# Two cross-attention layers with linear attention and an expert mixture between

A Trainium2 kernel in raw Bass, and a series of changes to it. Each change is traced through the code, then its result is given.

The kernel is written per engine in one block, and every order between engines is a semaphore count. Keys and values are projected in four passes of seven chunks, the keys split into three bf16 parts, and stored to DRAM scratch; most passes run beside the attention heads through `x_bank`. Each attention layer walks 16 heads in 14 groups of seven key tiles: the tensor engine makes scores in `bank[0]` to `bank[3]`, the scalar engine takes Exp, and values accumulate in `bank[4]`, while the maxima of later heads come from `bank[6]` and `bank[7]`. After the heads, numerators and denominators are gathered, divided by the vector engine and projected by `wo`. Linear attention and an eight-expert mixture run between the two attention layers, and the large weights of linear attention and of both mixtures share `region_w`.

## The inputs

The reference program's inputs, by name, type and shape:

~~~text
x: float32 [1, 128, 256]
ctx_512: float32 [1, 12544, 128]
L0_xattn_Wq: float32 [256, 256]
L0_xattn_bq: float32 [256]
L0_xattn_Wk: float32 [128, 256]
L0_xattn_bk: float32 [256]
L0_xattn_Wv: float32 [128, 256]
L0_xattn_bv: float32 [256]
L0_xattn_Wo: float32 [256, 256]
L0_xattn_bo: float32 [256]
L0_attn_Wq: float32 [256, 1024]
L0_attn_Wk: float32 [256, 1024]
L0_attn_Wv: float32 [256, 1024]
L0_attn_Wo: float32 [1024, 256]
L0_attn_bo: float32 [256]
L0_ffn_ln_gamma: float32 [256]
L0_ffn_ln_beta: float32 [256]
L0_ffn_gate_w: float32 [8, 256]
L0_ffn_w1: float32 [8, 512, 256]
L0_ffn_w2: float32 [8, 256, 512]
L1_xattn_Wq: float32 [256, 256]
L1_xattn_Wkv: float32 [512, 128]
L1_xattn_Wo: float32 [256, 256]
L1_attn_Wq: float32 [256, 256]
L1_attn_Wk: float32 [256, 256]
L1_attn_Wv: float32 [256, 256]
L1_attn_Wu: float32 [256, 256]
L1_attn_Wo: float32 [256, 256]
L1_ffn_Wg: float32 [16, 256]
L1_ffn_We_gate: float32 [16, 128, 256]
L1_ffn_We_up: float32 [16, 128, 256]
L1_ffn_We_down: float32 [16, 256, 128]
L1_ffn_Ws_gate: float32 [512, 256]
L1_ffn_Ws_up: float32 [512, 256]
L1_ffn_Ws_down: float32 [256, 512]
L1_ffn_Wsg: float32 [1, 256]
~~~

## The kernel

This version passes the check below. Parts that the changes do not touch are left out, as marked.

~~~python
from contextlib import ExitStack
import concourse.bass as bass
import numpy as np
from concourse import mybir
F32 = mybir.dt.float32
BF16 = mybir.dt.bfloat16
ALU = mybir.AluOpType
ACT = mybir.ActivationFunctionType
AX = mybir.AxisListType
P = 128
D = 256
DC = D // P
CD = 128
KEYS = 12544
HEADS = 16
HD = D // HEADS
VW = HD + 1
TILES = KEYS // P
CHUNK = 1792
CHUNKS = KEYS // CHUNK
CT = CHUNK // P
UNIT = 448
UNITS = KEYS // UNIT
UPC = CHUNK // UNIT
GT = 7
GROUPS = TILES // GT
FIRST = CHUNKS + 1
GPC = CT // GT
GH = 8
BATCHES = 4
REST_SLOTS = 2
PREP = (("K", 0, 1), ("K", 1, 3), ("K", 2, 5), ("K", 3, 7), ("V", 0, 9), ("V", 1, 10), ("V", 2, 11), ("V", 3, 13))
FIRST_PREP = (("K", 0), ("K", 1), ("V", 0), ("K", 2), ("V", 1), ("K", 3), ("V", 2), ("V", 3))
V_TILES = ((0, 3), (3, 6), (6, 10), (10, 14))
V_BEFORE_MAX = 3
HALF_READ = 3
K_AT = {j: n for kind, n, j in PREP if kind == "K"}
V_AT = {j: n for kind, n, j in PREP if kind == "V"}
MAX_AHEAD = 6
EARLY = -(-MAX_AHEAD // UPC)
STACK = 6 * HD
QPART = (0, 0, 0, 1, 1, 2)
KROWS = ((0, 3), (48, 2), (80, 1))
SROWS = STACK + 3
LH, LD = 16, 64
LEPS = 1e-3
E0, F0 = 8, 512
E1, F1 = 16, 128
FS = 512
SLOTS1 = E1 + FS // F1
EPP = SLOTS1 // (GH // 2)
LN_EPS = 1e-5
_CONSTS = {"ident": P, "causal": P, "numsel": 2 * P - HD, "densel": 2 * P - HD, "blockdiag": P,
# ... lines 54 to 63 left out
    def put(name, a):
        lo, hi = _const_at(name)
        out[:, lo:hi] = a
# ... lines 67 to 78 left out
def program(nc, a, out):
    ctx = ExitStack()
    with ctx:
        def sb(name, shape, dt=F32):
            return ctx.enter_context(nc.sbuf_tensor(name, shape, dt))
        sems = {}
        def sem(name):
            if name not in sems:
                sems[name] = ctx.enter_context(nc.semaphore(name))
            return sems[name]
        k_scratch = nc.dram_tensor("k_scratch", [2, HEADS, 3, HD, KEYS], BF16, kind="Internal").ap()
        v_scratch = nc.dram_tensor("v_scratch", [2 * HEADS, P, TILES * VW], F32, kind="Internal").ap()
        q_scratch = nc.dram_tensor("q_scratch", [2, 3, D, P], BF16, kind="Internal").ap()
        consts = sb("consts", [P, sum(_CONSTS.values())])
        def const(name):
            lo, hi = _const_at(name)
            return consts[:, lo:hi]
# ... lines 96 to 113 left out
        attnT = sb("attnT", [P, DC, P])
        rden = sb("rden", [P, DC, P])
        qf = sb("qf", [P, DC, P])
        qr = sb("qr", [P, DC, P])
        qp = sb("qp", [P, DC, 3, P], BF16)
        qstack = sb("qstack", [P, HEADS, P], BF16)
        maxima = sb("maxima", [P, 2, UNITS])
        negmax = sb("negmax", [P, 2, 1])
        negrest = sb("negrest", [P, 2, 1])
        gates = sb("gates", [P, 7, E1])
        negparts = sb("negparts", [P, 2, 3], BF16)
        unity = sb("unity", [P, 1])
        identb = sb("identb", [P, P], BF16)
        region_k = sb("region_k", [P, 2 * KEYS], BF16)
        kstack = region_k[:, :].rearrange("p (b k) -> p b k", b=2)
        as_f = region_k[:, :].bitcast(F32)
        h0T = as_f[:, KEYS - 32 * P:KEYS].rearrange("p (f n) -> p f n", f=32)
        region_w = sb("region_w", [P, 16384])
        lin_w = region_w[:, 0:DC * 3072].rearrange("p (k n) -> p k n", k=DC)
        lin_wo = region_w[:, 6144:8192].rearrange("p (f c) -> p f c", f=8)
        w2 = region_w[:, 0:32 * D].rearrange("p (f c) -> p f c", f=32)
        w1 = region_w[:, 8192:16384].rearrange("p (k n) -> p k n", k=DC)
        we_in = region_w[:, 0:DC * 2 * 20 * P].rearrange("p (k s f) -> p k s f", k=DC, s=2)
        we_out = region_w[:, 10240:10240 + 20 * D].rearrange("p (e c) -> p e c", e=20)
        o_heads = sb("o_heads", [P, HEADS, P])
        PARTS = CHUNK * 3 // 2
        VRING = GH * CT * VW
# ... lines 141 to 163 left out
        o2 = linq[:, 4:6, :].rearrange("p a b -> p (a b)")
        o2sq = linq[:, 6:8, :].rearrange("p a b -> p (a b)")
        o2T = link[:, 0:2, :]
        h1T = vbuf[:, :, :].rearrange("p a b -> p (a b)")[:, 0:20 * P].rearrange("p (e n) -> p e n", e=20)
        acc = link[:, 0:8, :].rearrange("p a b -> p (a b)").rearrange("p (s c) -> p s c", s=4)
        silu_g = probs[:, :, 0:4 * P]
        psum = ctx.enter_context(nc.psum_tensor("psum", [P, 8, 512], F32))
        bank = [psum[:, b, :] for b in range(8)]
        s_slots = [psum[:, 0:2, :].rearrange("p a b -> p (a b)"), psum[:, 2:4, :].rearrange("p a b -> p (a b)")]
        o_bank = bank[4]
        x_bank = bank[5]
        a_banks = [bank[6], bank[7]]
        block = ctx.enter_context(nc.Block())
        KREST_AHEAD, VBATCH_AHEAD = 2, BATCHES
        REDUCED_AHEAD = 2
        SPLIT_AHEAD = REST_SLOTS
        STORED_K, STORED_V = 16 * GH, 16
        def prep_use(p, c):
            return FIRST // 2 + CHUNKS * p + c - FIRST
        def halves(eng, layer, pair):
            for half in range(2):
                p = (2 * layer + half + 1) % 4
                some = lambda c: c if p else None
                first = half * (GH // 2)
                with eng.Fori(first, first + GH // 2 - 1) as i:
                    c = 2 * (i - first) + p % 2
                    pair(i, False, p, (some(c), some(c + 1)))
                pair(first + GH // 2 - 1, half == 1, p, (None if p % 2 else some(CHUNKS - 1), None))
        def batch_tiles(m):
            return range(*V_TILES[m])
        def once(eng, name, *pairs):
            for dst, src in pairs:
                eng.dma_start(dst, src).then_inc(sem(name), 16)
            return 16 * len(pairs)
        on_all = lambda v: v.rearrange("(a n) -> a n", a=1).broadcast_to([P, v.shape[0]])
        def vcols(buf, t):
            return vbuf[:, buf, t * VW:t * VW + 32]
# ... lines 201 to 207 left out
        def _(sp):
# ... lines 209 to 211 left out
            def load_ctx(c, buf, half):
                at = half * (CHUNK // 2)
                sp.dma_start(ctx_buf[buf][:, at:at + CHUNK // 2],
                             a["ctxT"][:, bass.ds(c * CHUNK + at, CHUNK // 2)])\
                    .then_inc(sem(f"ctx_loaded{buf}_{half}"), 16)
# ... lines 217 to 222 left out
            def store_v(p, c, g, buf):
                sp.wait_ge(sem("v_batch_done"), VBATCH_AHEAD + BATCHES * (g + 1))
                sp.dma_start(v_scratch[GH * p:GH * (p + 1), :, bass.ds(c * CT * VW, CT * VW)]
                             .rearrange("h p n -> p h n"),
# ... lines 227 to 245 left out
            def after_chunk(p, c, g, buf, ahead=None):
                if ahead is not None:
                    sp.wait_ge(sem("v_in_psum"), BATCHES * (g + 1))
                    for half in range(2):
                        load_ctx(c + ahead, buf, half)
# ... lines 251 to 259 left out
            def load_k(layer, h, buf, c):
                stack(sp, layer, h, buf, slice(c * CHUNK, (c + 1) * CHUNK), f"k_loaded{buf}_{c}")
            def load_v(layer, h, buf):
                sp.dma_start(vbuf[:, buf, 0:TILES * VW],
                             v_scratch[bass.ds(layer * HEADS + h, 1)].rearrange("a p n -> p (a n)"))\
                    .then_inc(sem(f"v_loaded{buf}"), 16)
            def load_ones(buf):
                sp.dma_start(kstack[STACK:SROWS, buf, :], a["ones"]).then_inc(sem(f"ones_loaded{buf}"), 16)
            def second_stack_start(layer):
                for c in range(EARLY):
                    load_k(layer, 1, 1, c)
# ... lines 271 to 279 left out
            def attention_loads(layer):
# ... lines 281 to 304 left out
                def head(h, par, more, p, c, new_piece, extra=None):
                    g = CHUNKS * (p or 0) + c if p else None
                    for cc in range(CHUNKS):
# ... lines 308 to 314 left out
                        if p and cc == 5 and not (isinstance(c, int) and c == CHUNKS - 1):
                            sp.wait_ge(sem("v_in_psum"), BATCHES * g + HALF_READ)
                            load_ctx(c + 1, 0, 0)
                        if extra and cc == 5:
                            extra()
                    if p:
                        if not (isinstance(c, int) and c == CHUNKS - 1):
                            sp.wait_ge(sem("v_in_psum"), BATCHES * (g + 1))
                            load_ctx(c + 1, 0, 1)
                        store_v(p, c, g, 0)
                    if more:
                        sp.wait_ge(sem("head_done"), base + h + 1)
                        if new_piece:
                            sp.wait_ge(sem("v_stored0"), STORED_V * (prep_use(new_piece, CHUNKS) + 1))
# ... lines 329 to 334 left out
                        def lin_in():
                            cols = bass.ds(n * (3072 // 4), 3072 // 4)
                            once(sp, "lin_weights_loaded",
                                 (lin_w[:, :, cols], a["lin_w"].rearrange("(k p) n -> p k n", p=P)[:, :, cols]))
                        def lin_out():
                            once(sp, "lin_weights_loaded",
                                 (lin_wo[:, bass.ds(2 * n, 2), :],
                                  a["lin_wo"].rearrange("(f p) c -> p f c", p=P)[:, bass.ds(2 * n, 2), :]))
# ... lines 343 to 347 left out
                        def experts_out():
                            once(sp, "experts_loaded",
                                 (we_out[:, bass.ds(n * EPP, EPP), :],
                                  a["we_out"].rearrange("(e p) c -> p e c", p=P)[:, bass.ds(n * EPP, EPP), :]))
# ... lines 352 to 372 left out
                            sp.wait_ge(sem(f"ctx_loaded0_{part}"), 16 * (prep_use(3, CHUNKS) + 1))
                        once(sp, "lin2_weights_loaded",
                             (w_q2, a["w_q2"].rearrange("(k p) n -> p k n", p=P)),
                             (w_o2, a["w_o2"].rearrange("(k p) n -> p k n", p=P)))
            attention_loads(0)
            sp.wait_ge(sem("head_done"), HEADS)
            load_ones(0)
            for c in range(CHUNKS):
                load_k(1, 0, 0, c)
            second_stack_start(1)
            w2_rows = a["w2"].rearrange("(f p) c -> p f c", p=P)
            sp.wait_ge(sem("lin_v_in_psum"), 2)
            once(sp, "w2_loaded", (w2[:, 0:24, :], w2_rows[:, 0:24, :]))
            sp.wait_ge(sem("block_out"), 2)
            once(sp, "w2_loaded", (w2[:, 24:32, :], w2_rows[:, 24:32, :]))
            for h in range(2):
                load_v(1, h, h)
            sp.wait_ge(sem("h0_in_psum"), E0)
            for half in range(2):
                load_ctx(0, 0, half)
            sp.wait_ge(sem("expert_in_psum"), E0)
            load_ones(1)
            stack_q(1)
            attention_loads(1)
            sp.wait_ge(sem("out_ready"), 1)
            sp.dma_start(out, xs[:, 6, :]).then_inc(sem("out_stored"), 16)
            sp.wait_ge(sem("out_stored"), 16)
        @block.tensor
        def _(pe):
            mm, tr = pe.matmul, pe.transpose
            def transpose_xhat(k, src, slot, b):
                for c in range(DC):
                    ins = tr(bank[b][:, c * P:(c + 1) * P], src[:, c * P:(c + 1) * P], ident)
                ins.then_inc(sem("xhatT_in_psum"), 1)
# ... lines 407 to 413 left out
            def k_unit(p, buf, n, b):
                mm(b[:, 0:UNIT], wk[:, p * P:(p + 1) * P], ctx_buf[buf][:, n * UNIT:(n + 1) * UNIT],
                   start=True, stop=True).then_inc(sem("k_in_psum"), 1)
# ... lines 417 to 421 left out
            def max_matmul(n, a_, qh, keys):
                pe.wait_ge(sem("unit_reduced"), REDUCED_AHEAD + n - 1)
                mm(a_banks[a_ % 2][:, 0:UNIT], qstack[0:STACK, bass.ds(qh, 1), :], keys, start=True, stop=True)\
                    .then_inc(sem("unit_in_psum"), 1)
# ... lines 426 to 430 left out
            def first_prep(c, use, buf, stack=True, p=0):
                for kind, n in FIRST_PREP:
# ... lines 433 to 437 left out
                    else:
                        if stack and n == BATCHES - 1:
                            first_stack_units(c - 2, buf, use - 1)
                        pe.wait_ge(sem("v_batch_done"), BATCHES * c + n + 1)
                        v_batch(p, buf, n, bank[2 + n])
            first_prep(0, 0, 0, stack=False)
# ... lines 444 to 465 left out
            def attention(layer):
# ... lines 467 to 473 left out
                def max_row(h, par):
                    pe.wait_ge(sem("negmax_split"), base + h + 1)
                    tr(x_bank[96:99, 0:P // 2].bitcast(BF16), negparts[:, par, :], identb[:, :])\
                        .then_inc(sem("negmax_in_psum"), 1)
                def prep_beside(p, c, j):
                    g = CHUNKS * p + c
                    for at, (kind, n, beside) in enumerate(PREP):
                        if beside != j:
                            continue
                        if kind == "K" and n % 2 == 0:
                            pe.wait_ge(sem(f"ctx_loaded0_{n // 2}"), 16 * (prep_use(p, c) + 1))
                        if at == 0:
                            pe.wait_ge(sem("v_batch_done"), VBATCH_AHEAD + BATCHES * g)
                        elif PREP[at - 1][0] == "K":
                            pe.wait_ge(sem("k_rest_done"), KREST_AHEAD + UPC * g + PREP[at - 1][1] + 1)
                        else:
                            pe.wait_ge(sem("v_batch_done"), VBATCH_AHEAD + BATCHES * g + PREP[at - 1][1] + 1)
                        if kind == "K":
                            k_unit(p, 0, n, x_bank)
                        else:
                            v_batch(p, 0, n, x_bank)
                def scores(h, par, j):
                    if j == 0:
                        pe.wait_ge(sem("qstack_max_ready"), base + h + 1)
                        pe.wait_ge(sem(f"ones_loaded{par}"), 16 * (layer + 1))
                    for t in range(GT):
# ... lines 500 to 503 left out
                def values(h, par, j, loads):
                    pe.wait_ge(sem("exp_done"), (base + h) * GROUPS + j + 1)
                    if j == 0:
                        pe.wait_ge(sem("o_copied"), base + h + 1)
                        pe.wait_ge(sem(f"v_loaded{par}"), 16 * (layer * (HEADS // 2) + loads + 1))
                        pe.wait_ge(sem("vbuf_padded"), layer + 1)
                    for t in range(GT):
                        tile, g = j * GT + t, (j * GT + t) % 4
                        ins = mm(o_bank[32 * g:32 * g + 32, 0:P], vcols(par, tile),
                                 probs[:, j % 2, t * P:(t + 1) * P], start=(tile < 4), stop=(tile >= TILES - 4))
                    if j == GROUPS - 1:
                        ins.then_inc(sem("head_done"), 1)
                pe.wait_ge(sem("k_rest_done"), KREST_AHEAD + UPC * (CHUNKS * (2 * layer + 1) + 1))
                pe.wait_ge(sem("v_batch_done"), VBATCH_AHEAD + BATCHES * (CHUNKS * (2 * layer + 1) + 1))
                pe.wait_ge(sem("q_stacked"), 96 * (layer + 1))
                if layer == 1:
# ... lines 520 to 525 left out
                def pair(i, last, p, chunks):
                    for par in range(2):
                        h = 2 * i + par
                        end = last and par == 1
                        for j in range(GROUPS):
                            if j == GROUPS - 2 and not end:
                                if chunks[par] is not None:
                                    pe.wait_ge(sem("v_batch_done"),
                                               VBATCH_AHEAD + BATCHES * (CHUNKS * p + chunks[par]) + V_BEFORE_MAX)
                                max_row(h + 1, 1 - par)
                            if j < GROUPS - 1:
                                scores(h, par, j + 1)
                            elif not end:
                                scores(h + 1, 1 - par, 0)
                            def unit(a_):
                                if a_ < UNITS and not end:
                                    max_unit(h + 1, 1 - par, a_, i + par)
                                elif a_ >= UNITS and not last:
                                    max_unit(h + 2, par, a_ - UNITS, i + 1)
                            unit(2 * j + MAX_AHEAD)
                            if chunks[par] is not None:
                                prep_beside(p, chunks[par], j)
                            unit(2 * j + 1 + MAX_AHEAD)
                            values(h, par, j, i)
                halves(pe, layer, pair)
                for g in range(DC):
                    for hh in range(8):
                        h = 8 * g + hh
                        pe.wait_ge(sem("o_copied"), 1 + base + h + 1)
                        lo = P - HD - HD * hh
                        mm(bank[g][:, 0:P], numsel[:, lo:lo + P], o_heads[:, h, :], start=(hh == 0), stop=(hh == 7))
                    for hh in range(8):
                        lo = P - HD - HD * hh
                        ins = mm(bank[2 + g][:, 0:P], densel[:, lo:lo + P], o_heads[:, 8 * g + hh, :],
                                 start=(hh == 0), stop=(hh == 7))
                    ins.then_inc(sem("o_gathered"), 1)
                pe.wait_ge(sem("attnT_ready"), layer + 1)
                pe.wait_ge(sem("mid_weights_loaded"), 16 * 11)
                for g in range(DC):
                    ins = mm(bank[6][:, 0:D], attnT[:, g, :], wo[:, layer, g, :], start=(g == 0), stop=(g == DC - 1))
                ins.then_inc(sem("block_out"), 1)
            def normed(k, b):
                pe.wait_ge(sem("xhat_ready"), k + 1 if k < 3 else k)
                transpose_xhat(k, xhat, 0, b)
            pe.wait_ge(sem("identb_ready"), 1)
            attention(0)
            normed(1, 0)
            pe.wait_ge(sem("lin_weights_loaded"), 32 * (GH // 2))
            pe.wait_ge(sem("xhatT_ready"), 2)
            for m in range(2):
                for f in range(8):
# ... lines 577 to 618 left out
            def expert_in0(e):
                b = 1 + e % 2
                if e >= 2:
                    pe.wait_ge(sem("h0_ready"), e - 1)
                for f in range(4):
                    for c in range(DC):
                        at = e * F0 + f * P
                        ins = mm(bank[b][:, f * P:(f + 1) * P], w1[:, c, at:at + P], xhatT[:, 0, c, :],
                                 start=(c == 0), stop=(c == DC - 1))
                ins.then_inc(sem("h0_in_psum"), 1)
            def gate_logits(w, n, b, par):
                for c in range(DC):
                    ins = mm(bank[b][:, 0:n], xhatT[:, par, c, :], w[:, c, :], start=(c == 0), stop=(c == DC - 1))
                ins.then_inc(sem("logits_in_psum"), 1)
            expert_in0(0)
            expert_in0(1)
            pe.wait_ge(sem("rn_ready"), 1)
            transpose_xhat(3, rn, 0, 3)
            pe.wait_ge(sem("xhatT_ready"), 4)
            gate_logits(gate0, E0, 0, 1)
            pe.wait_ge(sem("w2_loaded"), 32)
            for e in range(E0):
                if e >= 1 and e + 1 < E0:
                    expert_in0(e + 1)
                b = 4 + e % 4
                if e >= 4:
                    pe.wait_ge(sem("expert_mixed"), e - 3)
                pe.wait_ge(sem("h0_ready"), e + 1)
                for f in range(4):
                    ins = mm(bank[b][:, 0:D], h0T[:, 4 * e + f, :], w2[:, 4 * e + f, :], start=(f == 0), stop=(f == 3))
                ins.then_inc(sem("expert_in_psum"), 1)
            normed(4, 0)
            pe.wait_ge(sem("xhatT_ready"), 5)
            project_q(1, 0, 1)
            pe.wait_ge(sem("expert_mixed"), E0)
            chunk_before_layer1()
            attention(1)
# ... lines 656 to 690 left out
            def experts_in(r):
                if r >= 2:
                    pe.wait_ge(sem("h1_ready"), r - 1)
                for s in range(2):
                    for f in range(4):
                        for c in range(DC):
                            at = (4 * r + f) * P
                            ins = mm(bank[1 + 2 * (r % 2) + s][:, f * P:(f + 1) * P], we_in[:, c, s, at:at + P],
                                     xhatT[:, 0, c, :], start=(c == 0), stop=(c == DC - 1))
                    ins.then_inc(sem("gate_in_psum" if s == 0 else "up_in_psum"), 1)
            def experts_out(r):
                pe.wait_ge(sem("h1_ready"), r + 1)
                for e in range(4 * r, 4 * r + 4):
                    b = (0, 5, 6)[e % 3]
                    if e < 16:
                        if e >= 3:
                            pe.wait_ge(sem("expert_mixed"), E0 + e - 2)
                        mm(bank[b][:, 0:D], h1T[:, e, :], we_out[:, e, :], start=True, stop=True)\
                            .then_inc(sem("expert_in_psum"), 1)
# ... lines 710 to 713 left out
                if r == 4:
                    ins.then_inc(sem("shared_in_psum"), 1)
            experts_in(0)
            experts_in(1)
            for r in range(5):
                experts_out(r)
                if r + 2 < 5:
                    experts_in(r + 2)
        @block.scalar
        def _(act):
            def std(k):
                act.wait_ge(sem("var_ready"), k + 1)
                act.activation(small[:, 10:11], small[:, 8:9], ACT.Sqrt).then_inc(sem("std_ready"), 1)
            std(0)
            act.wait_ge(sem("bk_zeroed"), 1)
            act.wait_ge(sem("kv_weights_loaded"), 64)
            for buf in range(2):
                act.sem_inc(sem(f"k_stored{buf}"), STORED_K)
            def first_part(p, g, use, buf, n, b):
                if n == 0:
                    act.wait_ge(sem(f"k_stored{buf}"), STORED_K * (use + 1))
                act.wait_ge(sem("k_in_psum"), UPC * g + n + 1)
                act.activation(k_parts[buf][:, 0, n * UNIT:(n + 1) * UNIT], b[:, 0:UNIT],
                               ACT.Identity, bias=bk[:, p:p + 1]).then_inc(sem("k1_done"), 1)
            def second_part(g, buf, n):
                act.wait_ge(sem("k_rest_done"), KREST_AHEAD + UPC * g + n + 1)
                act.activation(k_parts[buf][:, 1, n * UNIT:(n + 1) * UNIT], k_rest[:, n % REST_SLOTS, :], ACT.Copy)\
                    .then_inc(sem("k2_done"), 1)
# ... lines 742 to 747 left out
            def first_stack(c, par, uses):
                act.wait_ge(sem(f"k_stored{par}"), STORED_K * (uses + 1))
                stack(act, 0, 0, 0, bass.ds(c * CHUNK, CHUNK), f"first_stack_loaded{par}")
            def first_prep(c, use, buf, p=0):
                two_parts(p, c, use, buf, bank[0:2])
                first_stack(c - 1, 1 - buf, use + buf)
# ... lines 754 to 760 left out
            def attention(layer):
                base = layer * HEADS
                def exp_group(h, j):
                    act.wait_ge(sem("scores_done"), (base + h) * GROUPS + j + 1)
                    act.activation(probs[:, j % 2, :], s_slots[j % 2][:, 0:GT * P], ACT.Exp)\
                        .then_inc(sem("exp_done"), 1)
                def put_max(h, par):
                    act.wait_ge(sem("negmax_in_psum"), base + h + 1)
                    act.activation(qstack[96:99, bass.ds(h, 1), :],
                                   x_bank[96:99, 0:P // 2].bitcast(BF16), ACT.Copy)\
                        .then_inc(sem("qstack_max_ready"), 1)
                def copy_out(h, par):
                    act.wait_ge(sem("head_done"), base + h + 1)
                    if layer == 0:
                        act.wait_ge(sem("v_stored1"), STORED_V * (FIRST // 2 + 1))
                    ins = act.activation(o_heads[:, bass.ds(h, 1), :], o_bank[:, 0:P], ACT.Copy)
                    ins.then_inc(sem("o_copied"), 1)
                if layer == 0:
                    act.sem_inc(sem("o_copied"), 1)
                if layer == 1:
                    two_parts(3, 3 * CHUNKS, prep_use(3, 0), 0, bank[2:4])
                act.wait_ge(sem("q_stacked"), 96 * (layer + 1))
                put_max(0, 0)
                def pair(i, last, p, chunks):
                    for par in range(2):
                        h = 2 * i + par
                        for j in range(1, GROUPS):
                            exp_group(h, j)
                            if j - 1 in K_AT and chunks[par] is not None:
                                c = chunks[par]
                                first_part(p, CHUNKS * p + c, prep_use(p, c), 0, K_AT[j - 1], x_bank)
                            if j == GROUPS - 2 and not (last and par == 1):
                                put_max(h + 1, 1 - par)
                        if not (last and par == 1):
                            exp_group(h + 1, 0)
                        copy_out(h, par)
                exp_group(0, 0)
                halves(act, layer, pair)
            attention(0)
            std(1)
            for f in range(2):
                act.wait_ge(sem("lin_v_in_psum"), f + 1)
                act.activation(linv[:, 512 * f:512 * (f + 1)], bank[5 + f], ACT.Copy).then_inc(sem("lin_v_ready"), 1)
            for f in range(2):
                act.wait_ge(sem("lin_rsum_spread"), 1)
                act.activation(linq[:, 4 * f:4 * f + 4, :].rearrange("p f n -> p (f n)"), bank[1 + f], ACT.Copy)\
                    .then_inc(sem("lin_spread_ready"), 1)
            std(2)
            std(3)
            act.wait_ge(sem("gate_neg_ready"), 1)
            act.activation(small[:, 40:40 + E0], bank[0][:, 0:E0], ACT.Exp, bias=small[:, 12:13],
                           accum_out=small[:, 13:14]).then_inc(sem("gate_exp_ready"), 1)
            for e in range(E0):
                act.wait_ge(sem("h0_in_psum"), e + 1)
                act.activation(h0T[:, 4 * e:4 * e + 4, :], bank[1 + e % 2].rearrange("p (f n) -> p f n", f=4),
                               ACT.Gelu).then_inc(sem("h0_ready"), 1)
            std(4)
            attention(1)
            std(5)
            act.wait_ge(sem("kvu_in_psum"), 2)
            act.activation(kvu[:, 2 * D:3 * D], bank[3][:, 0:D], ACT.Silu).then_inc(sem("u2_ready"), 1)
            act.wait_ge(sem("o2_sumsq_ready"), 1)
            act.activation(small[:, 64:80], small[:, 40:56], ACT.Sqrt).then_inc(sem("o2_norm_ready"), 1)
            std(6)
            act.wait_ge(sem("gate_neg_ready"), 2)
            act.activation(small[:, 40:40 + E1], bank[7][:, 0:E1], ACT.Exp, bias=small[:, 12:13],
                           accum_out=small[:, 13:14]).then_inc(sem("gate_exp_ready"), 1)
            act.activation(small[:, 14:15], bank[7][:, E1:E1 + 1], ACT.Sigmoid).then_inc(sem("sigmoid_ready"), 1)
            for r in range(5):
                act.wait_ge(sem("gate_in_psum"), r + 1)
# ... lines 831 to 834 left out
        def _(pool):
            def cast(dst, src):
                return pool.tensor_tensor(dst, src, unity[:, :].broadcast_to(list(src.shape)), ALU.mult)
            pool.memset(unity[:, :], 1.0).then_inc(sem("unity_ready"), 1)
            pool.wait_ge(sem("unity_ready"), 1)
            def split_unit(g, buf, n, both=True):
                cols = slice(n * UNIT, (n + 1) * UNIT)
                rest = k_rest[:, n % REST_SLOTS, :]
                if both:
                    pool.wait_ge(sem("k_rest_done"), KREST_AHEAD + UPC * g + n + 1)
                    cast(k_parts[buf][:, 1, cols], rest).then_inc(sem("k2_done"), 1)
                pool.wait_ge(sem("k2_done"), UPC * g + n + 1)
                pool.tensor_tensor(k_parts[buf][:, 2, cols], rest, k_parts[buf][:, 1, cols], ALU.subtract)\
                    .then_inc(sem("k_unit_split"), 1)
            pool.sem_inc(sem("k_unit_split"), SPLIT_AHEAD)
            with pool.Fori(0, FIRST // 2) as i:
                for buf in range(2):
                    for n in range(UPC):
                        split_unit(2 * i + buf, buf, n, both=False)
            def split_max(h, par, layer):
                n = layer * HEADS + h
                pool.wait_ge(sem("negmax_ready"), n + 1)
                cast(negparts[:, par, 0:1], negmax[:, par]).then_inc(sem("split_step"), 1)
                pool.wait_ge(sem("split_step"), 3 * n + 1)
                pool.tensor_tensor(negrest[:, par], negmax[:, par], negparts[:, par, 0:1], ALU.subtract)\
                    .then_inc(sem("split_step"), 1)
                pool.wait_ge(sem("split_step"), 3 * n + 2)
                cast(negparts[:, par, 1:2], negrest[:, par]).then_inc(sem("split_step"), 1)
                pool.wait_ge(sem("split_step"), 3 * n + 3)
                pool.tensor_tensor(negparts[:, par, 2:3], negrest[:, par], negparts[:, par, 1:2], ALU.subtract)\
                    .then_inc(sem("negmax_split"), 1)
            for layer in range(2):
                for n in range(UPC if layer == 1 else 0):
                    split_unit(CHUNKS * 3, 0, n, both=False)
                split_max(0, 0, layer)
                def pair(i, last, p, chunks):
                    for par in range(2):
                        if chunks[par] is not None:
                            for n in range(UPC):
                                split_unit(CHUNKS * p + chunks[par], 0, n)
                        if not (last and par == 1):
                            split_max(2 * i + par + 1, 1 - par, layer)
                halves(pool, layer, pair)
        @block.vector
        def _(dve):
            steps = [0]
            def after(ins):
                ins.then_inc(sem("dve_step"), 1)
                steps[0] += 1
                dve.wait_ge(sem("dve_step"), steps[0])
            def stats(k, src):
                after(dve.bn_stats(small[:, 0:6], src))
                after(dve.bn_aggr(small[:, 6:8], small[:, 0:6]))
                dve.tensor_scalar(small[:, 8:9], small[:, 7:8], LN_EPS, None, ALU.add)\
                    .then_inc(sem("var_ready"), 1)
                dve.wait_ge(sem("std_ready"), k + 1)
                after(dve.reciprocal(small[:, 11:12], small[:, 10:11]))
            def layernorm(k, src):
                stats(k, src)
                dve.tensor_scalar(xhat[:, :], src, small[:, 6:7], small[:, 11:12], ALU.subtract, ALU.mult)\
                    .then_inc(sem("xhat_ready"), 1)
            def copy_xhatT(k, par, b):
                dve.wait_ge(sem("xhatT_in_psum"), k + 1)
                dve.tensor_copy(xhatT[:, par].rearrange("p c n -> p (c n)"), bank[b][:, 0:D])\
                    .then_inc(sem("xhatT_ready"), 1)
            def split_q(layer, b):
                dve.wait_ge(sem("q_in_psum"), layer + 1)
# ... lines 902 to 904 left out
                        ins = dve.tensor_scalar(qf[:, g, :], src, bq[:, g:g + 1], HD ** -0.5, ALU.add, ALU.mult)
                    else:
                        ins = dve.tensor_scalar(qf[:, g, :], src, HD ** -0.5, None, ALU.mult)
                after(ins)
                if layer == 1:
                    dve.wait_ge(sem("q_stored"), 16 * DC)
                after(dve.tensor_copy(qp[:, :, 0, :], qf[:, :, :]))
                after(dve.tensor_tensor(qr[:, :, :], qf[:, :, :], qp[:, :, 0, :], ALU.subtract))
                after(dve.tensor_copy(qp[:, :, 1, :], qr[:, :, :]))
                dve.tensor_tensor(qp[:, :, 2, :], qr[:, :, :], qp[:, :, 1, :], ALU.subtract)\
                    .then_inc(sem("q_split"), 1)
            dve.memset(bk[:, DC:2 * DC], 0.0).then_inc(sem("bk_zeroed"), 1)
            after(dve.memset(bv[:, D:2 * D], 0.0))
            for buf in range(2):
                after(dve.memset(v_ring[buf][:, :, :, HD:VW].rearrange("p h t c -> p (h t c)"), 1.0))
            dve.memset(vbuf[:, :, TILES * VW:], 0.0).then_inc(sem("vbuf_padded"), 1)
            dve.wait_ge(sem("x_loaded"), 16)
            layernorm(0, xs[:, 0, :])
            dve.sem_inc(sem("unit_reduced"), REDUCED_AHEAD)
            dve.sem_inc(sem("k_rest_done"), KREST_AHEAD)
            dve.sem_inc(sem("v_batch_done"), VBATCH_AHEAD)
            for buf in range(2):
                dve.sem_inc(sem(f"v_stored{buf}"), STORED_V)
            dve.wait_ge(sem("kv_weights_loaded"), 64)
            def k_remainder(p, g, buf, n, b):
                dve.wait_ge(sem("k_unit_split"), UPC * g + n + 1)
                dve.wait_ge(sem("k1_done"), UPC * g + n + 1)
                dve.scalar_tensor_tensor(k_rest[:, n % REST_SLOTS, :], b[:, 0:UNIT], bk[:, p:p + 1],
                                         k_parts[buf][:, 0, n * UNIT:(n + 1) * UNIT],
                                         ALU.add, ALU.subtract).then_inc(sem("k_rest_done"), 1)
            def v_to_ring(p, g, use, buf, m, b):
                if m == 0:
                    dve.wait_ge(sem(f"v_stored{buf}"), STORED_V * (use + 1))
                tiles = batch_tiles(m)
                nt = len(tiles)
                dve.wait_ge(sem("v_in_psum"), BATCHES * g + m + 1)
                dve.tensor_tensor(
                    v_ring[buf][:, :, tiles[0]:tiles[0] + nt, 0:HD].rearrange("p h t d -> p t h d"),
                    b[:, 0:nt * P].rearrange("p (t h d) -> p t h d", h=GH, d=HD),
                    bv[:, p * P:(p + 1) * P].rearrange("p (a h d) -> p a h d", a=1, d=HD)
                    .broadcast_to([P, nt, GH, HD]), ALU.add).then_inc(sem("v_batch_done"), 1)
            def reduce_scores(n, par, u, b):
                dve.wait_ge(sem("unit_in_psum"), n + 1)
                dve.tensor_reduce(maxima[:, par, bass.ds(u, 1)], b[:, 0:UNIT], AX.X, ALU.max)\
                    .then_inc(sem("unit_reduced"), 1)
            def reduce_first_stack(c):
                for n in range(UPC):
                    reduce_scores(UPC * c + n, 0, UPC * c + n, a_banks[n % 2])
# ... lines 953 to 977 left out
            def attention(layer):
                base = layer * HEADS
                def reduce_unit(h, par, u):
                    n = (base + h) * UNITS + u
                    reduce_scores(n, par, u, a_banks[u % 2])
                    if u == UNITS - 1:
                        dve.wait_ge(sem("unit_reduced"), REDUCED_AHEAD + n + 1)
                        dve.tensor_reduce(negmax[:, par], maxima[:, par], AX.X, ALU.max, negate=True)\
                            .then_inc(sem("negmax_ready"), 1)
                if layer == 1:
                    chunk_before_layer1()
                for u in range(UNITS - UPC if layer == 0 else 0, UNITS):
                    reduce_unit(0, 0, u)
                for u in range(MAX_AHEAD):
                    reduce_unit(1, 1, u)
                def pair(i, last, p, chunks):
                    for par in range(2):
                        h = 2 * i + par
                        for j in range(GROUPS):
                            for q in (2 * j, 2 * j + 1):
                                u = q + MAX_AHEAD
                                if u < UNITS and not (last and par == 1):
                                    reduce_unit(h + 1, 1 - par, u)
                                elif u >= UNITS and not last:
                                    reduce_unit(h + 2, par, u - UNITS)
                                if chunks[par] is None:
                                    continue
                                c = chunks[par]
                                if q % 2 and j in K_AT:
                                    k_remainder(p, CHUNKS * p + c, 0, K_AT[j], x_bank)
                                if q % 2 == 0 and j in V_AT:
                                    v_to_ring(p, CHUNKS * p + c, prep_use(p, c), 0, V_AT[j], x_bank)
                halves(dve, layer, pair)
                dve.wait_ge(sem("o_gathered"), 2 * layer + 2)
                after(dve.reciprocal(rden[:, :, :], psum[:, 2:4, 0:P]))
                dve.tensor_tensor(attnT[:, :, :], psum[:, 0:2, 0:P], rden[:, :, :], ALU.mult)\
                    .then_inc(sem("attnT_ready"), 1)
            def add_block(k, b, res, dst):
                dve.wait_ge(sem("block_out"), k)
                after(dve.tensor_tensor(dst, bank[b][:, 0:D], res, ALU.add))
            attention(0)
            dve.wait_ge(sem("mid_weights_loaded"), 16 * 11)
            after(dve.tensor_tensor(xb[:, 0, :], xs[:, 0, :], bias_rows[:, 0, :], ALU.add))
            add_block(1, 6, xb[:, 0, :], xs[:, 1, :])
            layernorm(1, xs[:, 1, :])
            dve.tensor_tensor(xb[:, 1, :], xs[:, 1, :], bias_rows[:, 1, :], ALU.add).then_inc(sem("xb_ready"), 1)
            copy_xhatT(1, 1, 0)
            for n in range(4):
                dve.wait_ge(sem("lin_qk_in_psum"), n + 1)
                dst = (linq, link)[n // 2][:, 4 * (n % 2):4 * (n % 2) + 4, :]
                dve.tensor_scalar(dst, bank[1 + n].rearrange("p (f n) -> p f n", f=4), 0.0, LEPS, ALU.max, ALU.add)\
                    .then_inc(sem("lin_qk_ready"), 1)
            by_parity = lin_aT.rearrange("p (f r) n -> p r f n", r=2)
            for f in range(2):
                dve.wait_ge(sem("lin_scores_in_psum"), f + 1)
                for r in range(2):
# ... lines 1034 to 1037 left out
            dve.wait_ge(sem("lin_sums_in_psum"), 1)
            dve.reciprocal(lin_rd, bank[0][0:LH, 0:P]).then_inc(sem("lin_rsum_ready"), 1)
            dve.wait_ge(sem("lin_av_in_psum"), 1)
            for f in range(2):
                dve.wait_ge(sem("lin_spread_ready"), f + 1)
                dve.tensor_tensor(lin_oT[:, 4 * f:4 * f + 4, :], bank[5 + f].rearrange("p (f n) -> p f n", f=4),
                                  linq[:, 4 * f:4 * f + 4, :], ALU.mult).then_inc(sem("lin_oT_ready"), 1)
            dve.wait_ge(sem("xb_ready"), 1)
            add_block(2, 7, xb[:, 1, :], xs[:, 2, :])
# ... lines 1047 to 1079 left out
            after(dve.tensor_tensor(rn[:, :], rn[:, :], bias_rows[:, 2, :], ALU.mult))
            dve.tensor_tensor(rn[:, :], rn[:, :], bias_rows[:, 3, :], ALU.add).then_inc(sem("rn_ready"), 1)
            copy_xhatT(3, 1, 3)
            mixture_weights(0, 0, E0, const("rev0"), False)
# ... lines 1084 to 1140 left out
def kernel(**inputs):
# ... lines 1142 to 1167 left out
    for name, x in arrays.items():
# ... lines 1169 to 1171 left out
        t = nc.dram_tensor(f"in_{name}", x.shape, mybir.dt.from_np(x.dtype), kind="ExternalInput").ap()
        aps[name] = t.bitcast(BF16) if name == "ones" else t
    out = nc.dram_tensor("out", (P, D), F32, kind="ExternalOutput").ap()
# ... lines 1175 to 1178 left out
~~~

## The check

Each version is built for the chip and then run in the instruction-level simulator with its race detector on. The run must end, and the outputs must be finite and agree with the reference within bounds. A version can fail by a data race (a PSUM bank conflict among them), a semaphore race, a deadlock, NaN or inf, wrong values, a read of memory that it has not written, or a refusal by the build. The simulator fills memory that was never written with NaN and refuses most reads of bytes that still belong to an earlier tile.

## Change 1, to the kernel above

~~~diff
--- before.py
+++ after.py
@@ -382,9 +382,9 @@
             second_stack_start(1)
             w2_rows = a["w2"].rearrange("(f p) c -> p f c", p=P)
             sp.wait_ge(sem("lin_v_in_psum"), 2)
-            once(sp, "w2_loaded", (w2[:, 0:24, :], w2_rows[:, 0:24, :]))
+            once(sp, "w2_start_loaded", (w2[:, 0:24, :], w2_rows[:, 0:24, :]))
             sp.wait_ge(sem("block_out"), 2)
-            once(sp, "w2_loaded", (w2[:, 24:32, :], w2_rows[:, 24:32, :]))
+            once(sp, "w2_end_loaded", (w2[:, 24:32, :], w2_rows[:, 24:32, :]))
             for h in range(2):
                 load_v(1, h, h)
             sp.wait_ge(sem("h0_in_psum"), E0)
@@ -636,8 +636,9 @@
             transpose_xhat(3, rn, 0, 3)
             pe.wait_ge(sem("xhatT_ready"), 4)
             gate_logits(gate0, E0, 0, 1)
-            pe.wait_ge(sem("w2_loaded"), 32)
             for e in range(E0):
+                if e in (0, 6):
+                    pe.wait_ge(sem("w2_start_loaded" if e == 0 else "w2_end_loaded"), 16)
                 if e >= 1 and e + 1 < E0:
                     expert_in0(e + 1)
                 b = 4 + e % 4
~~~

The single semaphore `w2_loaded` becomes `w2_start_loaded` and `w2_end_loaded`, one per DMA into `w2`, and the tensor engine waits for them at `e == 0` and `e == 6`. Two things are to be checked: whether no matmul before `e == 6` reads `w2[:, 24:32, :]`, and whether 16 on `w2_start_loaded` means that all of `w2[:, 0:24, :]` has landed.

The second matmul of expert `e` reads `w2[:, 4 * e + f, :]` for `f` from 0 to 3. Experts 0 to 5 therefore read rows 0 to 23, and rows 24 to 31 belong to experts 6 and 7. At `e == 6` the wait on `w2_end_loaded` stands in front of that matmul in the tensor queue, so no end row is read ahead of it. The wait can be met: the second DMA needs `block_out` at 2, and the vector engine waits for that same count in `add_block(2, 7, xb[:, 1, :], xs[:, 2, :])` before it raises `rn_ready`, which the tensor engine awaits ahead of the loop.

`once` gets a single pair in each call, so each new semaphore receives one DMA's increment of 16. The Trainium skill, page "DMA: Bandwidth & Descriptors", states that the full 16 means all data has landed. With no second DMA adding to `w2_start_loaded`, 16 there covers all 24 rows. Both waits precede the eighth `expert_in_psum`, so the sync engine's later wait for `E0` still follows both loads.

Verdict: it passes the check.

Result: the version passed the check.

## Change 2, on top of change 1

This one passes the check and is taken as given; a later change starts from it.

~~~diff
--- before.py
+++ after.py
@@ -31,6 +31,8 @@
 REST_SLOTS = 2
 PREP = (("K", 0, 1), ("K", 1, 3), ("K", 2, 5), ("K", 3, 7), ("V", 0, 9), ("V", 1, 10), ("V", 2, 11), ("V", 3, 13))
 FIRST_PREP = (("K", 0), ("K", 1), ("V", 0), ("K", 2), ("V", 1), ("K", 3), ("V", 2), ("V", 3))
+GATHERS = ([(h, den) for h in range(8) for den in (0, 1)] + [(h, 1) for h in range(8, HEADS - 1)]
+           + [(h, 0) for h in range(8, HEADS - 1)])
 V_TILES = ((0, 3), (3, 6), (6, 10), (10, 14))
 V_BEFORE_MAX = 3
 HALF_READ = 3
@@ -123,6 +125,7 @@
         gates = sb("gates", [P, 7, E1])
         negparts = sb("negparts", [P, 2, 3], BF16)
         unity = sb("unity", [P, 1])
+        eps = sb("eps", [P, 1])
         identb = sb("identb", [P, P], BF16)
         region_k = sb("region_k", [P, 2 * KEYS], BF16)
         kstack = region_k[:, :].rearrange("p (b k) -> p b k", b=2)
@@ -173,6 +176,7 @@
         o_bank = bank[4]
         x_bank = bank[5]
         a_banks = [bank[6], bank[7]]
+        num_banks, den_banks = (bank[6], bank[7]), (bank[7], bank[5])
         block = ctx.enter_context(nc.Block())
         KREST_AHEAD, VBATCH_AHEAD = 2, BATCHES
         REDUCED_AHEAD = 2
@@ -547,21 +551,30 @@
                                 prep_beside(p, chunks[par], j)
                             unit(2 * j + 1 + MAX_AHEAD)
                             values(h, par, j, i)
+                            if end:
+                                n = len(GATHERS)
+                                for at in range(j * n // GROUPS, (j + 1) * n // GROUPS):
+                                    gather(*GATHERS[at])
+                def gather(h, den):
+                    g, hh = h // 8, h % 8
+                    if h == 0 and not den:
+                        pe.wait_ge(sem("mid_weights_loaded"), 16 * 11)
+                        pe.wait_ge(sem("unit_reduced"), REDUCED_AHEAD + (base + HEADS) * UNITS)
+                    if h == 8 and not den:
+                        pe.wait_ge(sem("attnT_ready"), DC * layer + 1)
+                    if h == 8 and den:
+                        pe.wait_ge(sem("v_batch_done"), VBATCH_AHEAD + BATCHES * CHUNKS * (3 + layer))
+                    pe.wait_ge(sem("o_copied"), 1 + base + h + 1)
+                    lo = P - HD - HD * hh
+                    ins = mm((den_banks if den else num_banks)[g][:, 0:P], (densel if den else numsel)[:, lo:lo + P],
+                             o_heads[:, h, :], start=(hh == 0), stop=(hh == 7))
+                    if den and hh == 7:
+                        ins.then_inc(sem("o_gathered"), 1)
                 halves(pe, layer, pair)
+                for den in range(2):
+                    gather(HEADS - 1, den)
                 for g in range(DC):
-                    for hh in range(8):
-                        h = 8 * g + hh
-                        pe.wait_ge(sem("o_copied"), 1 + base + h + 1)
-                        lo = P - HD - HD * hh
-                        mm(bank[g][:, 0:P], numsel[:, lo:lo + P], o_heads[:, h, :], start=(hh == 0), stop=(hh == 7))
-                    for hh in range(8):
-                        lo = P - HD - HD * hh
-                        ins = mm(bank[2 + g][:, 0:P], densel[:, lo:lo + P], o_heads[:, 8 * g + hh, :],
-                                 start=(hh == 0), stop=(hh == 7))
-                    ins.then_inc(sem("o_gathered"), 1)
-                pe.wait_ge(sem("attnT_ready"), layer + 1)
-                pe.wait_ge(sem("mid_weights_loaded"), 16 * 11)
-                for g in range(DC):
+                    pe.wait_ge(sem("attnT_ready"), DC * layer + g + 1)
                     ins = mm(bank[6][:, 0:D], attnT[:, g, :], wo[:, layer, g, :], start=(g == 0), stop=(g == DC - 1))
                 ins.then_inc(sem("block_out"), 1)
             def normed(k, b):
@@ -724,7 +737,7 @@
         def _(act):
             def std(k):
                 act.wait_ge(sem("var_ready"), k + 1)
-                act.activation(small[:, 10:11], small[:, 8:9], ACT.Sqrt).then_inc(sem("std_ready"), 1)
+                act.activation(small[:, 10:11], small[:, 7:8], ACT.Sqrt, bias=eps[:, :]).then_inc(sem("std_ready"), 1)
             std(0)
             act.wait_ge(sem("bk_zeroed"), 1)
             act.wait_ge(sem("kv_weights_loaded"), 64)
@@ -808,13 +821,17 @@
                     .then_inc(sem("lin_spread_ready"), 1)
             std(2)
             std(3)
+            def gelu(e):
+                act.wait_ge(sem("h0_in_psum"), e + 1)
+                act.activation(h0T[:, 4 * e:4 * e + 4, :], bank[1 + e % 2].rearrange("p (f n) -> p f n", f=4),
+                               ACT.Gelu).then_inc(sem("h0_ready"), 1)
+            gelu(0)
+            gelu(1)
             act.wait_ge(sem("gate_neg_ready"), 1)
             act.activation(small[:, 40:40 + E0], bank[0][:, 0:E0], ACT.Exp, bias=small[:, 12:13],
                            accum_out=small[:, 13:14]).then_inc(sem("gate_exp_ready"), 1)
-            for e in range(E0):
-                act.wait_ge(sem("h0_in_psum"), e + 1)
-                act.activation(h0T[:, 4 * e:4 * e + 4, :], bank[1 + e % 2].rearrange("p (f n) -> p f n", f=4),
-                               ACT.Gelu).then_inc(sem("h0_ready"), 1)
+            for e in range(2, E0):
+                gelu(e)
             std(4)
             attention(1)
             std(5)
@@ -915,6 +932,7 @@
                 dve.tensor_tensor(qp[:, :, 2, :], qr[:, :, :], qp[:, :, 1, :], ALU.subtract)\
                     .then_inc(sem("q_split"), 1)
             dve.memset(bk[:, DC:2 * DC], 0.0).then_inc(sem("bk_zeroed"), 1)
+            after(dve.memset(eps[:, :], LN_EPS))
             after(dve.memset(bv[:, D:2 * D], 0.0))
             for buf in range(2):
                 after(dve.memset(v_ring[buf][:, :, :, HD:VW].rearrange("p h t c -> p (h t c)"), 1.0))
@@ -1009,10 +1027,11 @@
                                 if q % 2 == 0 and j in V_AT:
                                     v_to_ring(p, CHUNKS * p + c, prep_use(p, c), 0, V_AT[j], x_bank)
                 halves(dve, layer, pair)
-                dve.wait_ge(sem("o_gathered"), 2 * layer + 2)
-                after(dve.reciprocal(rden[:, :, :], psum[:, 2:4, 0:P]))
-                dve.tensor_tensor(attnT[:, :, :], psum[:, 0:2, 0:P], rden[:, :, :], ALU.mult)\
-                    .then_inc(sem("attnT_ready"), 1)
+                for g in range(DC):
+                    dve.wait_ge(sem("o_gathered"), DC * layer + g + 1)
+                    after(dve.reciprocal(rden[:, g, :], den_banks[g][:, 0:P]))
+                    dve.tensor_tensor(attnT[:, g, :], num_banks[g][:, 0:P], rden[:, g, :], ALU.mult)\
+                        .then_inc(sem("attnT_ready"), 1)
             def add_block(k, b, res, dst):
                 dve.wait_ge(sem("block_out"), k)
                 after(dve.tensor_tensor(dst, bank[b][:, 0:D], res, ALU.add))
~~~

## Change 3, on top of change 2

~~~diff
--- before.py
+++ after.py
@@ -125,7 +125,6 @@
         gates = sb("gates", [P, 7, E1])
         negparts = sb("negparts", [P, 2, 3], BF16)
         unity = sb("unity", [P, 1])
-        eps = sb("eps", [P, 1])
         identb = sb("identb", [P, P], BF16)
         region_k = sb("region_k", [P, 2 * KEYS], BF16)
         kstack = region_k[:, :].rearrange("p (b k) -> p b k", b=2)
@@ -737,7 +736,7 @@
         def _(act):
             def std(k):
                 act.wait_ge(sem("var_ready"), k + 1)
-                act.activation(small[:, 10:11], small[:, 7:8], ACT.Sqrt, bias=eps[:, :]).then_inc(sem("std_ready"), 1)
+                act.activation(small[:, 10:11], small[:, 8:9], ACT.Sqrt).then_inc(sem("std_ready"), 1)
             std(0)
             act.wait_ge(sem("bk_zeroed"), 1)
             act.wait_ge(sem("kv_weights_loaded"), 64)
@@ -821,17 +820,13 @@
                     .then_inc(sem("lin_spread_ready"), 1)
             std(2)
             std(3)
-            def gelu(e):
+            act.wait_ge(sem("gate_neg_ready"), 1)
+            act.activation(small[:, 40:40 + E0], bank[0][:, 0:E0], ACT.Exp, bias=small[:, 12:13],
+                           accum_out=small[:, 13:14]).then_inc(sem("gate_exp_ready"), 1)
+            for e in range(E0):
                 act.wait_ge(sem("h0_in_psum"), e + 1)
                 act.activation(h0T[:, 4 * e:4 * e + 4, :], bank[1 + e % 2].rearrange("p (f n) -> p f n", f=4),
                                ACT.Gelu).then_inc(sem("h0_ready"), 1)
-            gelu(0)
-            gelu(1)
-            act.wait_ge(sem("gate_neg_ready"), 1)
-            act.activation(small[:, 40:40 + E0], bank[0][:, 0:E0], ACT.Exp, bias=small[:, 12:13],
-                           accum_out=small[:, 13:14]).then_inc(sem("gate_exp_ready"), 1)
-            for e in range(2, E0):
-                gelu(e)
             std(4)
             attention(1)
             std(5)
@@ -932,7 +927,6 @@
                 dve.tensor_tensor(qp[:, :, 2, :], qr[:, :, :], qp[:, :, 1, :], ALU.subtract)\
                     .then_inc(sem("q_split"), 1)
             dve.memset(bk[:, DC:2 * DC], 0.0).then_inc(sem("bk_zeroed"), 1)
-            after(dve.memset(eps[:, :], LN_EPS))
             after(dve.memset(bv[:, D:2 * D], 0.0))
             for buf in range(2):
                 after(dve.memset(v_ring[buf][:, :, :, HD:VW].rearrange("p h t c -> p (h t c)"), 1.0))
~~~

The tensor `eps` and its memset are removed, `std` takes the square root of `small[:, 8:9]` without a bias, and all Gelus follow the gate's Exp again. Two things are to be checked: whether `stats` writes `small[:, 8:9]` with `LN_EPS` added before `var_ready` rises, and whether the tensor engine reaches `gate_logits(gate0, E0, 0, 1)` without needing `h0_ready`.

In the version it starts from, `stats` still holds the `tensor_scalar` that adds `LN_EPS` to `small[:, 7:8]`, writes `small[:, 8:9]` and carries the increment of `var_ready`. Its input is complete because `bn_aggr` sits inside `after`. `std(k)` waits for `var_ready` at `k + 1`, so the root of `small[:, 8:9]` without a bias is the root of variance plus `LN_EPS`, and no instruction needs `eps`. The wait on `std_ready` keeps the next call from overwriting the column under the activation.

`expert_in0` waits for `h0_ready` only when `e >= 2`, so calls 0 and 1 fill `bank[1]` and `bank[2]` freely. The next waits are `rn_ready` and `xhatT_ready` at 4, both raised by the vector engine, by the last `rn` addition and by `copy_xhatT(3, 1, 3)`. Then `gate_logits` writes `bank[0]`, which the Exp reads. The first wait for a Gelu comes after that, at `e == 0`, so the logits are issued before any Gelu is needed. `bank[1]` and `bank[2]` are rewritten by calls 2 and 3 behind `h0_ready` at 1 and 2, after the Gelus read them.

Verdict: it passes the check.

Result: the version passed the check.

## Change 4, to the kernel above

~~~diff
--- before.py
+++ after.py
@@ -1018,7 +1018,7 @@
             attention(0)
             dve.wait_ge(sem("mid_weights_loaded"), 16 * 11)
             after(dve.tensor_tensor(xb[:, 0, :], xs[:, 0, :], bias_rows[:, 0, :], ALU.add))
-            add_block(1, 6, xb[:, 0, :], xs[:, 1, :])
+            add_block(1, 5, xb[:, 0, :], xs[:, 1, :])
             layernorm(1, xs[:, 1, :])
             dve.tensor_tensor(xb[:, 1, :], xs[:, 1, :], bias_rows[:, 1, :], ALU.add).then_inc(sem("xb_ready"), 1)
             copy_xhatT(1, 1, 0)
~~~

The first `add_block` call, after `attention(0)`, takes its matmul result from `bank[5]` instead of `bank[6]`. Two things are to be checked: whether `bank[5]` holds the product of `attnT` and `wo` when `block_out` reaches 1, and whether no other engine touches `bank[5]` while the vector engine adds it into `xs[:, 1, :]`.

`attention` on the tensor engine ends with `mm(bank[6][:, 0:D], attnT[:, g, :], wo[:, layer, g, :]` and attaches `block_out` to the last of these matmuls. The product therefore lies in `bank[6]`. `bank[5]` is `x_bank`. In layer 0 the second half of the heads prepares pass `p` = 2, and head 14 carries chunk 6. Its last entry, `("V", 3, 13)`, puts value tiles 10 to 13 into `x_bank`: 4 × 128 = 512 columns, as `v_to_ring` reads them. In head 15 `chunks[1]` is `None` and `end` is true, so neither `prep_beside` nor `max_row` writes the bank again, and the gathers use `bank[0]` to `bank[3]`. When `block_out` reaches 1, columns 0 to 255 of `bank[5]` hold projected values of tiles 10 and 11.

No race hides this. The tensor engine next waits in `normed(1, 0)` for `xhat_ready` at 2, which `layernorm(1, xs[:, 1, :])` raises after the addition. The read is ordered and finite, but `xs[:, 1, :]` becomes the residual plus unrelated value rows in place of the attention output, and every later stage builds on it.

Verdict: it gives wrong values.

Result: the version gave wrong values.

~~~text
output 0 (1, 128, 256): relative error 1.186e+00 (under 2e-2 is asked for); farthest at (0, 58, 191): 33.24982452392578 for -17.43834686279297
~~~
